# A change to a kernel

A Trainium2 kernel in raw Bass for eight cores. Each change is traced through the code before it is run; then its result is given, and at the end why.

## The inputs

From the reference program:

~~~python
kernel_name = 'mk_prb_d2_jaxref_r8_d1d3a8'
~~~

The reference program's inputs, by name, type and shape, before any split over the cores:

~~~text
L0_attn_x: float32 [4, 1024, 128]
L0_attn_WQ: float32 [128, 128]
L0_attn_WK: float32 [128, 128]
L0_attn_WO: float32 [128, 128]
L0_attn_Winv: float32 [128, 128]
L0_attn_U_b: float32 [128, 64]
L0_attn_V_b: float32 [128, 64]
L0_attn_W_b: float32 [128, 64]
L0_attn_bias_b: float32 [128]
L0_attn_U_t: float32 [128, 64]
L0_attn_V_t: float32 [128, 64]
L0_attn_W_t: float32 [128, 64]
L0_attn_X_t: float32 [128, 64]
L0_attn_bias_t: float32 [128]
L0_attn_alpha_bi: float32 []
L0_attn_alpha_tri: float32 []
L0_ffn_W1: float32 [8, 128, 512]
L0_ffn_b1: float32 [8, 512]
L0_ffn_W2: float32 [8, 256, 128]
L0_ffn_b2: float32 [8, 128]
L0_ffn_Wr: float32 [128, 8]
L0_ffn_br: float32 [8]
L1_attn_c_attn_w: float32 [128, 384]
L1_attn_c_attn_b: float32 [384]
L1_attn_c_proj_w: float32 [128, 128]
L1_attn_c_proj_b: float32 [128]
L1_ffn_w_freq_real: float32 [128, 128]
L1_ffn_w_freq_imag: float32 [128, 128]
L1_ffn_bias: float32 [128]
~~~

## The kernel

This version passes the check below. Parts that the changes do not touch are left out, as marked.

~~~python
from contextlib import ExitStack
import numpy as np
import concourse.bass as bass
from concourse import mybir
F32 = mybir.dt.float32
F32R = mybir.dt.float32r
ALU = mybir.AluOpType
ACT = mybir.ActivationFunctionType
AX = mybir.AxisListType
B, T, D, R = 4, 1024, 128, 64
E, HF = 8, 256
NH, HD = 16, 8
ST = 4
MASK = -10000.0
FAR = -1.0e38
EPS = 1e-5
N_CORES = 8
HALVES = N_CORES // B
P = 128
OWN = T // HALVES
NO = OWN // P
NG = OWN // ST
NTL = NO + 1
TOK = NTL * P
NX = NO + ST
CHUNKS = ((0, 3), (3, 5))
R_AT = (3, 2)
WARM = (10, 0)
LN2_AT = 5
QK_AT = E - 1
X2B = (6, 3)
SCALE = float(np.float32(1) / np.sqrt(np.float32(HD)))
LN1 = (slice(0, 3), slice(3, NX))
KW = 2 * NG + P
HG = 4
GH = NH // HG
KQ = 3 * HD
KM = KQ + 2
PARTS = ("local", "own", "other")
EARLY = dict(ident=P, Wr=E, br=E, desc=E, flag=1, nflag=1, otherm=1, low=2)
# ... lines 41 to 43 left out
def columns(pack):
    at, out = 0, {}
    for name, n in pack.items():
        out[name] = slice(at, at + n)
        at += n
    return out, at
class Chain:
    def __init__(self, eng, sem):
        self.eng, self.sem, self.n = eng, sem, 0
    def __call__(self, ins):
        self.n += 1
        ins.then_inc(self.sem, 1)
        self.eng.wait_ge(self.sem, self.n)
PAIRS = NO // 2
UNITS = HG * PAIRS
PW = 2 * P
SETS = 2 * len(PARTS)
MID = CHUNKS[0][1] * P
PIECES = [[("Q", 0, MID), ("K", 0, MID), ("K", MID, TOK), ("Q", MID, OWN)],
          [("Q", 0, MID), ("K", 0, MID), ("K", MID, TOK), ("Q", MID, OWN)]] + \
         [[("K", 0, OWN), ("K", OWN, TOK), ("Q", 0, OWN)]] * (HG - 2)
KZ = 3
MISC = "VYKMTU"
MB = 6
LEAD_MB = (6, 7, 6, 7, 4, 5, 6, 7, 4, 5, 4, 7, 6, 5)
AB = ((0, 1), (2, 3))
SB = (4, 5)
END_SB = (1, 3, 4, 5)
OB = 7
V_SLOTS = (((2, 5),), ((5, 6), (0, 2)))
EARLY_STEPS = [("K", 0, 0), ("K", 0, 1)]
GAP_STEPS = [("Y", 0, 0), ("V", 0, 0), ("K", 1, 0)]
# ... lines 76 to 99 left out
STEPS = late_steps()
ALL_STEPS = EARLY_STEPS + GAP_STEPS + STEPS
PIECE = {step[1:]: n for n, step in enumerate(s for s in ALL_STEPS if s[0] == "K")}
DVE_PIECE = PIECE[0, 2]
def fill_banks():
    steps = sum(kind in MISC for kind, _, _ in ALL_STEPS)
    order = LEAD_MB + (MB,) * (steps - len(LEAD_MB))
    return [(b, order[:n].count(b)) for n, b in enumerate(order)]
def score_bank(n):
    k = n - UNITS * SETS + 2 * len(END_SB)
    if k < 0:
        return SB[n % len(SB)], n - len(SB)
    return END_SB[k % len(END_SB)], n - len(END_SB) if k >= len(END_SB) - len(SB) else None
FILLS = fill_banks()
FILLS_OF = {b: sum(f[0] == b for f in FILLS) for b in (4, 5, 6, 7)}
SLOTS = 4
class Walk:
    def __init__(self):
        self.before = dict.fromkeys("VKANMSPOTYUF", 0)
    def run(self, do, steps):
        for step in steps:
            do(self, *step)
            self.before[step[0]] += 1
    def fills(self):
        return sum(self.before[k] for k in MISC)
    def misc(self):
        return FILLS[self.fills()][0]
    def of_bank(self):
        return FILLS[self.fills()][1]
    def piece(self):
        return self.before["K"]
def build(nc, a, out):
    with ExitStack() as ctx:
        def sb(name, shape, dt=F32):
            return ctx.enter_context(nc.sbuf_tensor(name, shape, dt))
        def sem(name):
            return ctx.enter_context(nc.semaphore(name))
        banks = ctx.enter_context(nc.psum_tensor("banks", [P, 8, 512], F32))
        bank = [banks[:, i, :] for i in range(8)]
        (early_at, early_n), (pack0_at, pack0_n), (pack1_at, pack1_n) = columns(EARLY), columns(PACK0), columns(PACK1)
        x = sb("x_tok", [P, NX, D])
# ... lines 141 to 143 left out
        e_ = {k: early[:, v] for k, v in early_at.items()}
        w = {k: pack0[:, v] for k, v in pack0_at.items()}
        w1 = {k: pack1[:, v] for k, v in pack1_at.items()}
        ident = e_["ident"]
# ... lines 148 to 150 left out
        xst, gsum = sb("xst", [P, NX, D]), sb("gsum", [P, 3, D])
        ones = sb("ones", [P, 512])
        xnT, z, zs = sb("xnT", [P, TOK]), sb("z", [P, TOK]), sb("zs", [P, TOK])
        carry = sb("carry", [P, 2])
        xh, xl = sb("xh", [P, TOK], F32R), sb("xl", [P, TOK], F32R)
        W1s = sb("W1s", [P, 2 * E, 2 * HF], F32R)
        KE = GH * TOK // (2 * HF)
        W1h, W1l = ([W1s[:, (k * KE + e) if e < KE else 2 * KE + k * (E - KE) + e - KE, :] for e in range(E)]
                    for k in range(2))
        LQ, LK, UB, UTb = sb("LQ", [P, 3 * R]), sb("LK", [P, 4 * R]), sb("UB", [P, D]), sb("UTb", [R + E + 1, D])
# ... lines 161 to 163 left out
        CW = max(hi - lo for lo, hi in CHUNKS) * P
# ... lines 165 to 199 left out
        expert_in = [sem(f"expert_in{e}") for e in range(E)]
        g_chain, d_chain = sem("g_chain"), sem("d_chain")
        g_const, mask_ready = sem("g_const"), sem("mask_ready")
        var_ready, root_ready = sem("var_ready"), sem("root_ready")
        ln_ready, xn_ready, xno_ready, gsum_ready = sem("ln_ready"), sem("xn_ready"), sem("xno_ready"), sem("gsum_ready")
        xT_ps, gT_ps, xT_ready, xl_ready = sem("xT_ps"), sem("gT_ps"), sem("xT_ready"), sem("xl_ready")
        scan_ready, z_ready = sem("scan_ready"), sem("z_ready")
        set1_ps, set1_sb, set2_ps, set2_sb = sem("set1_ps"), sem("set1_sb"), sem("set2_ps"), sem("set2_sb")
        bb_ready, g_ps, g_sb = sem("bb_ready"), sem("g_ps"), sem("g_sb")
        lg_ps, dif_ready, tanh_ready, w9_ready = sem("lg_ps"), sem("dif_ready"), sem("tanh_ready"), sem("w9_ready")
        w9_ps, w9T_ready, lg_used = sem("w9_ps"), sem("w9T_ready"), sem("lg_used")
        r_ps, r_act, r_dve = sem("r_ps"), sem("r_act"), sem("r_dve")
        w1h_ready, w1l_ready, w1l1_ready = sem("w1h_ready"), sem("w1l_ready"), sem("w1l1_ready")
        h_ps, sil_ready, h_used = sem("h_ps"), sem("sil_ready"), sem("h_used")
        y_ps, y_used = sem("y_ps"), sem("y_used")
        xn2_ready, xn2_ps, xn2T_ready, xn2l_ready = sem("xn2_ready"), sem("xn2_ps"), sem("xn2T_ready"), sem("xn2l_ready")
        wreph_ready, wrepl_ready, identr_ready = sem("wreph_ready"), sem("wrepl_ready"), sem("identr_ready")
# ... lines 217 to 227 left out
        def sub(c, t):
            return slice((t - CHUNKS[c][0]) * P, (t - CHUNKS[c][0] + 1) * P)
        def converted(piece):
            if piece == DVE_PIECE:
                return k0_ready, GH
            return qk_ready, piece + (piece < DVE_PIECE)
        def values_of(tile, h):
            lo = (tile * NH + h) * (HD + 1)
            return vall[:, lo:lo + 32]
        def pair(p):
            return slice(p * PW, (p + 1) * PW)
        def misc_full(eng, wk):
            eng.wait_ge(m_ps, wk.fills() + 1)
# ... lines 241 to 248 left out
            def layer1(wk, kind, g, i):
                if kind == "K" and wk.piece() == (PIECE[0, 1] if g == 0 else max(
                        PIECE[g, m] for m, v in enumerate(PIECES[g]) if v[0] == "K")):
                    sp.wait_ge(*converted(wk.piece()))
                    if g >= KZ:
                        sp.wait_ge(s_ps, (g - KZ + 1) * PAIRS * SETS)
                    n = TOK if g else PIECES[0][1][2]
                    for r in range(GH):
                        rows = slice(32 * r, 32 * r + 32)
                        sp.dma_start(kz[g % KZ][rows, r, 0:n].bitcast(F32),
                                     ks[rows, g % 2, 0:n].bitcast(F32)).then_inc(k_rows[g], 16)
# ... lines 260 to 269 left out
        def _(act):
            S = nc.scalar
# ... lines 272 to 276 left out
            def xn2_out(c):
                act.wait_ge(xn2_ps, c + 1)
                S.activation(xn2h[:, cols[c]], bank[X2B[c]][:, 0:width[c]], ACT.Copy).then_inc(xn2h_ready, 1)
            def xn2T_out(c):
                act.wait_ge(xn2l_ready, c + 1)
                S.activation(xn2T[:, cols[c]], bank[X2B[c]][:, 0:width[c]], ACT.Copy).then_inc(xn2T_ready, 1)
            def high(e):
                act.wait_ge(expert_in[e], 16)
                S.activation(W1h[e], experts[:, e, 0:2 * HF], ACT.Copy).then_inc(w1h_ready, 1)
            def xT_out(c):
                act.wait_ge(xl_ready, c + 1)
                S.activation(xnT[:, cols[c]], bank[6 + c][:, 0:width[c]], ACT.Copy).then_inc(xT_ready, 1)
            def xh_out(c):
                act.wait_ge(xT_ps, c + 1)
                S.activation(xh[:, cols[c]], bank[6 + c][:, 0:width[c]], ACT.Copy).then_inc(xh_ready, 1)
            def layer1(wk, kind, g, i):
                if kind == "K":
# ... lines 294 to 307 left out
                    S.activation(hp[piece % SLOTS][:, 0:n], o, ACT.Identity, scale=(lowq[:, :], e_["low"][:, 1:2])[k],
                                 bias=bl[:, k, g:g + 1]).then_inc(hp_ready if piece == DVE_PIECE else m_used[wk.misc()], 1)
                elif kind == "V":
                    misc_full(act, wk)
# ... lines 312 to 318 left out
                elif kind == "S":
# ... lines 320 to 323 left out
                    S.activation(pT[:, n % 8, :], bank[score_bank(n)[0]], ACT.Exp,
                                 bias=e_["otherm"] if PARTS[i // 2] == "other" else 0.0).then_inc(p_ready, 1)
                elif kind == "O":
                    act.wait_ge(p_used, len(PARTS) * (g + 1))
# ... lines 328 to 349 left out
            def others():
                act.wait_ge(ln_ready, 2)
                for t in range(NTL, NX):
                    S.activation(xst[:, t, :], x[:, t, :], ACT.Identity, scale=ln[:, 5, t:t + 1],
                                 bias=ln[:, 6, t:t + 1]).then_inc(xno_ready, 1)
                act.wait_ge(early_in, 16)
                S.activation(identr[:, :], ident, ACT.Copy).then_inc(identr_ready, 1)
            def folded():
                act.wait_ge(set2_ps, 1)
                S.activation(LQ[:, :], bank[6][:, 0:3 * R], ACT.Copy)
                S.activation(LK[:, 0:3 * R], bank[6][:, 3 * R:6 * R], ACT.Copy)
                S.activation(LK[:, 3 * R:4 * R], w["xt"], ACT.Copy)
                S.activation(UB[:, :], bank[6][:, 6 * R:6 * R + D], ACT.Identity, scale=w["al_rows"])
                S.activation(UT, bank[7][0:R, 0:D], ACT.Identity, scale=w["al_tri"][0:R, :])
                S.activation(b2a[0:1, :], bank[7][0:1, D:2 * D], ACT.Copy).then_inc(set2_sb, 1)
            def half_difference():
                act.wait_ge(dif_ready, 1)
                S.activation(gs[:, 3, :], gs[:, 2, :], ACT.Tanh, scale=0.5).then_inc(tanh_ready, 1)
            def routing_out():
                act.wait_ge(small_in, 2 * 16)
                act.wait_ge(w9_ps, 1)
                S.activation(w9T[:, 0:512], bank[6][R:R + E + 1, :], ACT.Copy)
                S.activation(w9T[:, 512:TOK], bank[6][R + 32:R + 32 + E + 1, 0:P], ACT.Copy).then_inc(w9T_ready, 1)
            for c in range(2):
                n = width[c]
                for e in range(E):
# ... lines 376 to 391 left out
                    if e == R_AT[c]:
                        act.wait_ge(r_ps, c * 5 + 1)
                        if c:
                            act.wait_ge(r_dve, 1)
                        S.activation(sa[:, 0:n], bank[6][:, 0:n], ACT.Copy).then_inc(r_act, 1)
                    if e == R_AT[c] + 1:
                        act.wait_ge(r_ps, c * 5 + 3)
                        S.activation(sc[:, 0:n], bank[6][0:R, 0:n], ACT.Copy).then_inc(r_act, 1)
                        if c == 0:
# ... lines 401 to 405 left out
                    if c == 0 and e == E - 1:
# ... lines 407 to 410 left out
                        S.activation(mloc_r[:, :], mloc[:, :], ACT.Copy).then_inc(identr_ready, 1)
                        S.activation(lowq[:, :], e_["low"][:, 0:1], ACT.Copy, scale=SCALE)
                        S.activation(bl[:, 1, :], w1["bqk"][:, HG:2 * HG], ACT.Identity, scale=e_["low"][:, 1:2])
                        S.activation(bqs[:, :], w1["bqk"][:, 0:HG], ACT.Copy, scale=SCALE).then_inc(identr_ready, 1)
                        act.wait_ge(identr_ready, 3)
                        S.activation(bl[:, 0, :], bqs[:, :], ACT.Identity, scale=e_["low"][:, 0:1]).then_inc(identr_ready, 1)
                    if c == 0 and e == 6:
                        act.wait_ge(g_ps, 1)
                        S.activation(aT[:, :, :], bank[7][:, 0:2 * D].rearrange("p (k n) -> p k n", k=2), ACT.Copy,
                                     scale=1.0 / D).then_inc(g_sb, 1)
                    if c == 1 and e == 0:
                        act.wait_ge(g_ps, 2)
                        S.activation(G[:, :], bank[7][:, 2 * D:3 * D], ACT.Copy).then_inc(g_sb, 1)
                    if c == 1 and e == LN2_AT:
                        xn2_out(0)
                    if c == 1 and e == LN2_AT + 1:
                        xn2T_out(0)
                    if c == 1 and e == QK_AT:
                        wk.run(layer1, EARLY_STEPS)
            S.activation(ln[:, 4, 0:1], ones[:, 0:1], ACT.Exp)
            wk.run(layer1, GAP_STEPS)
            xn2_out(1)
# ... lines 433 to 435 left out
        def _(pool):
            G_ = nc.gpsimd
# ... lines 438 to 443 left out
            def root(t, turn):
                pool.wait_ge(var_ready, turn)
                G_.tensor_tensor(ln[:, 2, t], ln[:, 1, t], power[:, t], ALU.pow).then_inc(root_ready, 1)
            def low(e):
                pool.wait_ge(w1h_ready, e + 1)
                G_.tensor_tensor(W1l[e], experts[:, e, 0:2 * HF], W1h[e].bitcast(F32),
                                 ALU.subtract).then_inc(w1l_ready, 1)
            root(LN1[0], 1)
            low(0)
            root(LN1[1], 2)
            pool.wait_ge(xn_ready, 2)
            pool.wait_ge(xno_ready, ST - 1)
            G_.tensor_tensor(gsum[:, 0, :], xst[:, NO, :], xst[:, NO + 1, :], ALU.add)
            link(G_.tensor_tensor(gsum[:, 1, :], xst[:, NO + 2, :], xst[:, NO + 3, :], ALU.add))
            G_.tensor_tensor(gsum[:, 2, :], gsum[:, 0, :], gsum[:, 1, :], ALU.add).then_inc(gsum_ready, 1)
            low(2)
            low(3)
            pool.wait_ge(rcount_in, 16)
            pool.wait_ge(scan_ready, 1)
            G_.tensor_tensor(z[:, 0:OWN], zs[:, 0:OWN], rcount[:, 0:OWN], ALU.mult).then_inc(z_ready, 1)
            for e in range(4, E):
                low(e)
            def masks_transposed():
                G_.memset(mstr[:, :], 0.0)
                link(G_.memset(mloc[:, :], 0.0))
                G_.affine_select(out=mstr[:, :], in_=mstr[:, :], compare_op=ALU.is_ge, fill=MASK,
                                 base=-(ST - 1), pattern=[[1, OWN]], channel_multiplier=-ST)
                link(G_.affine_select(out=mloc[:, :], in_=mloc[:, :], compare_op=ALU.is_ge, fill=MASK,
                                      base=0, pattern=[[1, P]], channel_multiplier=-1))
                for lo, other in ((0, 64), (64, 0)):
                    last = G_.memset(mloc[lo:lo + 64, other:other + 64], FAR)
                link(last)
                pool.sem_inc(mask_ready, 1)
            def clear():
                G_.memset(nm[:, :, :, :, :].bitcast(F32), 0.0)
                G_.memset(vall[:, (2 + NO) * NH * (HD + 1):], 0.0)
                G_.memset(vaug[:, :, :, HD:HD + 1], 1.0).then_inc(mask_ready, 1)
            def masks_clear():
                link(G_.memset(mask1[:, :, :], 0.0))
            def masks_global():
                G_.affine_select(out=mask1[:, :, 0:NG], in_=mask1[:, :, 0:NG], compare_op=ALU.is_ge, fill=MASK,
                                 base=-(ST - 1), pattern=[[P, NO], [-ST, NG]], channel_multiplier=1)
                pool.wait_ge(early_in, 16)
                G_.tensor_tensor(mask1[:, :, NG:2 * NG], ones[:, 0:NO * NG].rearrange("p (t k) -> p t k", t=NO),
                                 e_["otherm"].unsqueeze(2).broadcast_to([P, NO, NG]), ALU.mult)
            def masks_local():
                link(G_.affine_select(out=mask1[:, :, 2 * NG:KW], in_=mask1[:, :, 2 * NG:KW], compare_op=ALU.is_ge,
                                      fill=MASK, base=0, pattern=[[0, NO], [-1, P]], channel_multiplier=1))
                for lo, other in ((0, 64), (64, 0)):
                    last = G_.memset(mask1[lo:lo + 64, :, 2 * NG + other:2 * NG + other + 64], FAR)
                link(last)
                pool.sem_inc(mask_ready, 1)
            def weights_low():
                pool.wait_ge(wreph_ready, 1)
                G_.tensor_tensor(wrepl[:, :, :, :], wrep, wreph[:, :, :, :].bitcast(F32),
                                 ALU.subtract).then_inc(wrepl_ready, 1)
# ... lines 500 to 506 left out
            def layer1(wk, kind, g, i):
                if kind == "K" and wk.piece() != DVE_PIECE:
                    side, lo, hi = PIECES[g][i]
                    piece, n = wk.piece(), hi - lo
                    halves = kt[piece % SLOTS][:, 0:n], hp[piece % SLOTS][:, 0:n]
                    pool.wait_ge(m_used[wk.misc()], wk.of_bank() + 1)
                    if g >= 2 and side == "K":
                        pool.wait_ge(k_rows[g - 2], 16 * GH)
                    dst = qs[:, g, lo:hi] if side == "Q" else ks[:, g % 2, lo:hi]
                    G_.tensor_tensor(dst, halves[0], halves[1].bitcast(F32), ALU.subtract).then_inc(qk_ready, 1)
# ... lines 517 to 525 left out
        def _(dve):
            link = Chain(dve, d_chain)
            V = nc.vector
            def variance(t):
                even, odd = stats[:, t, 1], stats[:, t, 4]
                mean, var, s0, s1 = (ln[:, k, t] for k in (0, 1, 3, 4))
                V.tensor_tensor(s0, even, odd, ALU.add)
                V.tensor_tensor(s1, even, odd, ALU.subtract)
                link(V.tensor_tensor(var, stats[:, t, 2], stats[:, t, 5], ALU.add))
                V.tensor_scalar(mean, s0, 0.5, None, ALU.mult)
                V.tensor_scalar(var, var, 1.0 / D, EPS, ALU.mult, ALU.add)
                link(V.tensor_tensor(s1, s1, s1, ALU.mult))
                V.scalar_tensor_tensor(out=var, in0=s1, scalar=0.25, in1=var, op0=ALU.mult,
                                       op1=ALU.add).then_inc(var_ready, 1)
            def inverse_sd(t, turn):
                mean, var, r, s0, rstd, nmr = (ln[:, k, t] for k in (0, 1, 2, 3, 5, 6))
                dve.wait_ge(root_ready, turn)
                link(V.tensor_tensor(s0, r, r, ALU.mult))
                link(V.scalar_tensor_tensor(out=s0, in0=s0, scalar=-0.5, in1=var, op0=ALU.mult, op1=ALU.mult))
                link(V.scalar_tensor_tensor(out=rstd, in0=s0, scalar=1.5, in1=r, op0=ALU.add, op1=ALU.mult))
                if turn == 2:
                    link(V.scalar_tensor_tensor(out=nmr, in0=mean, scalar=-1.0, in1=rstd, op0=ALU.mult, op1=ALU.mult))
            def normalise(dst, t):
                return V.tensor_scalar(dst[:, t, :], x[:, t, :], ln[:, 0, t:t + 1], ln[:, 5, t:t + 1],
                                       ALU.subtract, ALU.mult)
            def statistics(lo, hi):
                for t in range(lo, hi):
                    last = V.bn_stats(stats[:, t, :], x[:, t, :])
                return last
            def normalise1(c):
                inverse_sd(LN1[c], c + 1)
                dve.sem_inc(ln_ready, 1)
                for t in range(*CHUNKS[c]):
                    last = normalise(xst, t)
                last.then_inc(xn_ready, 1)
            def x_low(c):
                dve.wait_ge(xh_ready, c + 1)
                V.tensor_tensor(xl[:, cols[c]], bank[6 + c][:, 0:width[c]], xh[:, cols[c]].bitcast(F32),
                                ALU.subtract).then_inc(xl_ready, 1)
# ... lines 565 to 576 left out
            def best_one():
                dve.wait_ge(lg_ps, 2)
                dve.wait_ge(early_in, 16)
                link(V.tensor_tensor(lg[:, :, :], bank[5][:, 3 * D:3 * D + NTL * E].rearrange("p (t e) -> p t e", t=NTL),
                                     e_["br"].unsqueeze(1).broadcast_to(wide), ALU.add))
                dve.sem_inc(lg_used, 1)
                top(lg[:, :, :], gt[:, 0, :, :], gs[:, 0, :], gs[:, 3, :])
            def second_best():
                link(V.scalar_tensor_tensor(out=gt[:, 1, :, :], in0=gt[:, 0, :, :], scalar=-3.0e38, in1=lg[:, :, :],
                                            op0=ALU.mult, op1=ALU.add))
                top(gt[:, 1, :, :], gt[:, 2, :, :], gs[:, 1, :], gs[:, 3, :])
                V.tensor_tensor(gs[:, 2, :], gs[:, 1, :], gs[:, 0, :], ALU.subtract).then_inc(dif_ready, 1)
            wide = [P, NTL, E]
            def top(logits, hot, best, tmp):
                link(V.tensor_reduce(best, logits, AX.X, ALU.max))
                link(V.tensor_tensor(hot, logits, best.unsqueeze(2).broadcast_to(wide), ALU.is_equal))
                link(V.tensor_tensor(hot, hot, e_["desc"].unsqueeze(1).broadcast_to(wide), ALU.mult))
                link(V.tensor_reduce(tmp, hot, AX.X, ALU.max))
                link(V.tensor_tensor(hot, hot, tmp.unsqueeze(2).broadcast_to(wide), ALU.is_equal))
            def running_sums():
                dve.wait_ge(gT_ps, 1)
                dve.wait_ge(g_const, 1)
                link(V.tensor_tensor_scan(zs[:, OWN:TOK], ones[:, 0:NG], bank[5][:, 0:P], 0.0, ALU.mult, ALU.add))
                link(V.tensor_tensor(carry[:, 0:1], zs[:, TOK - 1:TOK], e_["flag"], ALU.mult))
                V.tensor_tensor_scan(zs[:, 0:OWN], ones[:, 0:OWN], xnT[:, 0:OWN], carry[:, 0:1],
                                     ALU.mult, ALU.add).then_inc(scan_ready, 1)
                dve.wait_ge(scan_ready, 1)
                link(V.tensor_tensor(carry[:, 1:2], zs[:, OWN - 1:OWN], e_["nflag"], ALU.mult))
                dve.wait_ge(rcount_in, 16)
                V.scalar_tensor_tensor(out=z[:, OWN:TOK], in0=zs[:, OWN:TOK], scalar=carry[:, 1:2],
                                       in1=rcount[:, OWN:TOK], op0=ALU.add, op1=ALU.mult).then_inc(z_ready, 1)
            def routing():
                dve.wait_ge(tanh_ready, 1)
                V.tensor_scalar(gs[:, 0, :], gs[:, 3, :], -0.5, 0.5, ALU.mult, ALU.add)
                link(V.tensor_scalar(gs[:, 1, :], gs[:, 3, :], 0.5, 0.5, ALU.mult, ALU.add))
                V.tensor_tensor(gt[:, 0, :, :], gt[:, 0, :, :], gs[:, 0, :].unsqueeze(2).broadcast_to(wide), ALU.mult)
                link(V.tensor_tensor(gt[:, 2, :, :], gt[:, 2, :, :], gs[:, 1, :].unsqueeze(2).broadcast_to(wide), ALU.mult))
                V.tensor_tensor(w9[:, :, 1:E + 1], gt[:, 0, :, :], gt[:, 2, :, :], ALU.add).then_inc(w9_ready, 1)
            def statistics2(c, lo, hi):
                dve.wait_ge(y_used, c * E + E)
                return statistics(lo, hi)
            def normalise2(c):
                for t in range(*CHUNKS[c]):
                    last = normalise(xn2, t)
                last.then_inc(xn2_ready, 1)
            def tokens_low(c):
                dve.wait_ge(xn2h_ready, c + 1)
                V.tensor_tensor(xn2l[:, cols[c]], bank[X2B[c]][:, 0:width[c]], xn2h[:, cols[c]].bitcast(F32),
                                ALU.subtract).then_inc(xn2l_ready, 1)
            def weigh(c, e):
                k = c * E + e
                dve.wait_ge(w9_ready, 1)
                dve.wait_ge(y_ps, k + 1)
                if k:
                    dve.wait_ge(y_used, k)
                for t in range(*CHUNKS[c]):
                    last = V.scalar_tensor_tensor(out=x[:, t, :], in0=bank[4 + e % 2][:, sub(c, t)],
                                                  scalar=w9[:, t, e + 1:e + 2], in1=x[:, t, :],
                                                  op0=ALU.mult, op1=ALU.add)
                last.then_inc(y_used, 1)
            for c, (lo, hi) in enumerate(CHUNKS):
                n = width[c]
                for e in range(E):
                    for j in range(2):
                        u = c * 2 * E + 2 * e + j
                        dve.wait_ge(sil_ready, u + 1)
                        if u == 4:
                            dve.wait_ge(y_ps, 1)
                        V.scalar_tensor_tensor(out=actT[:, e % 2, j, 0:n], in0=bank[2 * (u % 2) + 1][:, 0:n],
                                               scalar=b1[:, 2 + j, e:e + 1], in1=sil[:, u % 2, 0:n],
                                               op0=ALU.add, op1=ALU.mult).then_inc(h_used, 1)
                        if u == 1:
                            x_low(1)
                        if u == 1:
                            best_one()
                        if u == 3:
                            running_sums()
                            second_best()
                    if c == 0 and e == 2:
                        routing()
                        weigh(0, 0)
                    if e == R_AT[c]:
                        dve.wait_ge(r_ps, c * 5 + 2)
                        dve.wait_ge(r_act, c * 2 + 1)
                        V.tensor_tensor(sB[:, 0:n], sa[:, 0:n], bank[7][:, 0:n], ALU.mult).then_inc(r_dve, 1)
                    if e == R_AT[c] + 1:
                        dve.wait_ge(r_ps, c * 5 + 4)
                        dve.wait_ge(r_act, c * 2 + 2)
                        V.tensor_tensor(tc[:, 0:n], sc[:, 0:n], bank[7][0:R, 0:n], ALU.mult).then_inc(r_dve, 1)
                        dve.wait_ge(r_dve, c * 4 + 2)
                        V.tensor_tensor(tri[:, cols[c]], tc[:, 0:n], bank[7][R:2 * R, 0:n], ALU.mult).then_inc(r_dve, 1)
                    if e == R_AT[c] + 2:
                        dve.wait_ge(r_ps, c * 5 + 5)
                        dve.wait_ge(y_used, c * E + e - 1)
                        V.tensor_tensor(x[:, lo:hi, :], x[:, lo:hi, :],
                                        bank[7][:, 0:n].rearrange("p (t d) -> p t d", d=D), ALU.add).then_inc(r_dve, 1)
                        dve.wait_ge(r_dve, c * 4 + 4)
                    if c * E + e >= 2:
                        weigh(*((c, e - 1) if e else (0, E - 1)))
                    if c and e == 0:
                        statistics2(0, 0, 1)
                    if c and e == 1:
                        link(statistics2(0, 1, CHUNKS[0][1]))
                    if c and e == LN2_AT - 3:
                        variance(slice(*CHUNKS[0]))
# ... lines 682 to 688 left out
            def layer1(wk, kind, g, i):
                if kind == "K" and wk.piece() == DVE_PIECE:
# ... lines 691 to 693 left out
                    for r in range(GH):
                        rows = slice(32 * r, 32 * r + 32)
                        V.scalar_tensor_tensor(out=kz[0][rows, r, lo:hi], in0=bank[wk.misc()][rows, 0:n],
                                                      scalar=w1["bqk"][rows, HG + g:HG + g + 1],
                                                      in1=hp[DVE_PIECE % SLOTS][rows, 0:n].bitcast(F32),
                                                      op0=ALU.add, op1=ALU.subtract).then_inc(k0_ready, 1)
                    dve.wait_ge(k0_ready, GH)
                    dve.sem_inc(m_used[wk.misc()], 1)
                elif kind == "Y":
                    lo, hi = CHUNKS[0] if i == 0 else (CHUNKS[1][0], NO)
                    misc_full(dve, wk)
                    V.tensor_tensor(x[:, lo:hi, :], x[:, lo:hi, :],
                                    bank[wk.misc()][:, 0:(hi - lo) * D].rearrange("p (t d) -> p t d", d=D),
                                    ALU.add).then_inc(m_used[wk.misc()], 1)
                    added.append((m_used[wk.misc()], wk.of_bank() + 1))
                elif kind == "A":
# ... lines 710 to 722 left out
                elif kind == "N":
                    top4 = mx[:, g % 2, :, :]
                    hi, lo = nm[:, g % 2, :, :, KQ], nm[:, g % 2, :, :, KQ + 1]
                    dve.wait_ge(a_used, 2 * GH * (g + 1))
                    V.tensor_scalar(hi, top4, -1.0, None, ALU.mult).then_inc(n_hi, 1)
                    dve.wait_ge(n_hi, g + 1)
                    V.scalar_tensor_tensor(out=lo, in0=top4, scalar=-1.0, in1=hi.bitcast(F32),
                                           op0=ALU.mult, op1=ALU.subtract).then_inc(n_ready, 1)
                elif kind == "M":
                    misc_full(dve, wk)
                    if g >= 2:
                        dve.wait_ge(s_ps, SETS * (g - 1))
                    V.tensor_tensor(qm[:, g % 2, :], bank[wk.misc()][:, 0:PW],
                                    qs[:, g // PAIRS, pair(g % PAIRS)].bitcast(F32), ALU.add).then_inc(qm_ready, 1)
                    dve.wait_ge(qm_ready, g + 1)
                    dve.sem_inc(m_used[wk.misc()], 1)
                elif kind == "T":
# ... lines 740 to 745 left out
                    V.tensor_tensor(on[:, 2 * p:2 * p + 2, heads * GH * HD:(heads + 1) * GH * HD]
                                    .rearrange("p t (r e) -> p t r e", r=GH),
                                    sums[:, :, :, 0:HD], inv.broadcast_to([P, 2, GH, HD]),
                                    ALU.mult).then_inc(m_used[wk.misc()], 1)
                elif kind == "F":
                    tiles = slice(2 * g, 2 * g + 2)
# ... lines 752 to 754 left out
                    V.tensor_tensor(x[:, tiles, :], x[:, tiles, :],
                                    bank[AB[g][0]][:, 0:PW].rearrange("p (t d) -> p t d", d=D),
                                    ALU.add).then_inc(out_ready, 1)
            added, wk = [], Walk()
            wk.run(layer1, EARLY_STEPS)
# ... lines 760 to 767 left out
        def _(pe):
            def mm(o, l, r_, first=True, last=True, **k):
                return pe.matmul(o, l, r_, start=first, stop=last, **k)
            cos, sin, nsin = (w1["dft"][:, k * D:(k + 1) * D] for k in range(3))
            real, imag = (w1["wf"][:, k * D:(k + 1) * D] for k in range(2))
            def transposes1(c):
                pe.wait_ge(xn_ready, c + 1)
                for t in range(*CHUNKS[c]):
                    last = pe.transpose(bank[6 + c][:, sub(c, t)], xst[:, t, :], ident)
                last.then_inc(xT_ps, 1)
            def warm_up(n):
                for _ in range(n):
                    mm(bank[3], kz0[:, 0, 0:P], kz0[:, 0, 0:512])
# ... lines 781 to 786 left out
            mm(bank[4][:, R:2 * R], w["Winv"], w["vb"][:, 0:R])
            pe.transpose(bank[4][:, 2 * R:2 * R + D], w["WO"], ident).then_inc(set1_ps, 1)
            warm_up(WARM[1])
            def logits(c):
                pe.wait_ge(xT_ready, c + 1)
                for t in range(*CHUNKS[c]):
                    last = mm(bank[5][:, 3 * D + t * E:3 * D + (t + 1) * E], xnT[:, t * P:(t + 1) * P], e_["Wr"])
                last.then_inc(lg_ps, 1)
            def folded():
                pe.wait_ge(xl_ready, 2)
                pe.wait_ge(set1_sb, 1)
                pe.wait_ge(bb_ready, 2)
                mm(bank[6][:, 0:3 * R], w["WQ"], w["vb"])
                mm(bank[6][:, 3 * R:6 * R], w["WK"], w["wb"])
                mm(bank[6][:, 6 * R:6 * R + D], w["ub"], woT[:, :])
                mm(bank[7][0:R, 0:D], w["ut"], woT[:, :])
                mm(bank[7][0:1, D:2 * D], bb[:, 1:2], woT[:, :]).then_inc(set2_ps, 1)
            def others_sum():
                pe.wait_ge(gsum_ready, 1)
                pe.wait_ge(lg_used, 1)
                pe.transpose(bank[5][:, 0:P], gsum[:, 2, :], ident).then_inc(gT_ps, 1)
            def hidden(c, e):
                n = width[c]
                pe.wait_ge(*((w1l1_ready, 1) if e == 1 else (w1l_ready, e + 1 - (e > 1))))
                for j in range(2):
                    u = c * 2 * E + 2 * e + j
                    if u >= 2:
                        pe.wait_ge(h_used, u - 1)
                    for half in range(2):
                        o, hcols = bank[2 * (u % 2) + half][:, 0:n], slice(half * HF + j * P, half * HF + (j + 1) * P)
                        mm(o, W1h[e][:, hcols], xh[:, cols[c]], True, False)
                        mm(o, W1h[e][:, hcols], xl[:, cols[c]], False, False)
                        last = mm(o, W1l[e][:, hcols], xh[:, cols[c]], False, True)
                    last.then_inc(h_ps, 1)
            def down(c, e):
                lo, hi = CHUNKS[c]
                pe.wait_ge(h_used, c * 2 * E + 2 * e + 2)
                if c * E + e >= 2:
                    pe.wait_ge(y_used, c * E + e - 1)
                for t in range(lo, hi):
                    for j in range(2):
                        last = mm(bank[4 + e % 2][:, sub(c, t)], actT[:, e % 2, j, sub(c, t)],
                                  experts[:, e, 2 * HF + j * D:2 * HF + (j + 1) * D], j == 0, j == 1)
                last.then_inc(y_ps, 1)
            def transposes2(c):
                pe.wait_ge(xn2_ready, c + 1)
                if c == 0:
                    pe.wait_ge(r_act, 4)
                for t in range(*CHUNKS[c]):
                    last = pe.transpose(bank[X2B[c]][:, sub(c, t)], xn2[:, t, :], ident)
                last.then_inc(xn2_ps, 1)
            def layer1(wk, kind, g, i):
                heads, p = g // PAIRS, g % PAIRS
                tiles = [slice(k * P, (k + 1) * P) for k in range(NO)]
                if kind in MISC:
                    if wk.of_bank():
                        pe.wait_ge(m_used[wk.misc()], wk.of_bank())
                    elif wk.misc() in SB:
                        pe.wait_ge(y_used, 2 * E)
                    o = bank[wk.misc()]
                if kind == "K":
# ... lines 848 to 947 left out
                elif kind == "Y":
                    lo, hi = CHUNKS[0] if i == 0 else (CHUNKS[1][0], NO)
                    if i == 0:
                        pe.wait_ge(g_sb, 2)
                    pe.wait_ge(xn2T_ready, i + 1)
                    for t in range(lo, hi):
# ... lines 954 to 969 left out
            for c, (lo, hi) in enumerate(CHUNKS):
                n, xc, zc = width[c], xnT[:, cols[c]], z[:, cols[c]]
                pe.wait_ge(xl_ready, c + 1)
                for e in range(E):
                    hidden(c, e)
                    if c == 0 and e < 2:
                        logits(e)
                    if c == 0 and e == 0:
                        transposes1(1)
                    if e == R_AT[c]:
                        if c == 0:
                            pe.wait_ge(set2_sb, 1)
                            pe.wait_ge(z_ready, 2)
                        else:
                            pe.wait_ge(r_dve, 4)
                            pe.wait_ge(g_sb, 2)
                        mm(bank[6][:, 0:n], LQ[:, 0:2 * R], xc).then_inc(r_ps, 1)
                        mm(bank[7][:, 0:n], LK[:, 0:2 * R], zc).then_inc(r_ps, 1)
                    if e == R_AT[c] + 1:
                        pe.wait_ge(r_act, c * 2 + 1)
                        mm(bank[6][0:R, 0:n], LQ[:, 2 * R:3 * R], xc).then_inc(r_ps, 1)
                        if c == 0:
                            pe.wait_ge(w9_ready, 1)
                            for t in range(NTL):
                                row, at = (R, t * P) if t < 4 else (R + 32, 0)
                                last = mm(bank[6][row:row + E + 1, at:at + P], w9[:, t, :], ident)
                            last.then_inc(w9_ps, 1)
                        pe.wait_ge(r_dve, c * 4 + 1)
                        mm(bank[7][:, 0:n], LK[:, 2 * R:4 * R], zc).then_inc(r_ps, 1)
                    if e == R_AT[c] + 2:
                        if c == 0:
                            pe.wait_ge(w9T_ready, 1)
                        pe.wait_ge(r_dve, c * 4 + 3)
                        for t in range(lo, hi):
                            s = sub(c, t)
                            mm(bank[7][:, s], sB[:, s], UB[:, :], True, False)
                            last = mm(bank[7][:, s], triw[:, t * P:(t + 1) * P], UTb[:, :], False, True)
                        last.then_inc(r_ps, 1)
                    if c == 1 and e == QK_AT:
                        pe.wait_ge(r_dve, 8)
                        pe.wait_ge(xn2T_ready, 1)
                        pe.wait_ge(wrepl_ready, 1)
                        wk.run(layer1, EARLY_STEPS)
                    if c == 0 and e == 2:
                        pe.wait_ge(scan_ready, 1)
                    if c == 0 and e == 1:
                        pe.wait_ge(set1_sb, 1)
                    if e or c:
                        down(*((c, e - 1) if e else (0, E - 1)))
                    if c == 0 and e == 1:
                        others_sum()
                        folded()
                    if c == 0 and e == 6:
                        pe.wait_ge(pack1_in, 16)
                        pe.wait_ge(r_dve, 4)
                        mm(bank[7][:, 0:D], real, cos, True, False)
                        mm(bank[7][:, 0:D], imag, sin, False, True)
                        mm(bank[7][:, D:2 * D], imag, cos, True, False)
                        mm(bank[7][:, D:2 * D], real, nsin, False, True).then_inc(g_ps, 1)
                    if c == 0 and e == 7:
                        pe.wait_ge(g_sb, 1)
                        mm(bank[7][:, 2 * D:3 * D], aT[:, 0, :], cos, True, False)
                        mm(bank[7][:, 2 * D:3 * D], aT[:, 1, :], nsin, False, True).then_inc(g_ps, 1)
                    if c == 1 and e == LN2_AT:
                        transposes2(0)
            down(1, E - 1)
# ... lines 1036 to 1039 left out
def constants(half):
    k = np.arange(P)
    low = np.zeros((P, 2))
# ... lines 1043 to 1047 left out
    made = dict(ident=np.eye(P), desc=np.tile(np.arange(E, 0, -1), (P, 1)), flag=np.full((P, 1), half),
                nflag=np.full((P, 1), 1 - half), otherm=np.full((P, 1), 0.0 if half else MASK), low=low,
                dft=np.concatenate([np.cos(angle), np.sin(angle), -np.sin(angle)], 1),
                rcount=np.tile(np.concatenate([own, other]), (P, 1)))
    return {n: np.ascontiguousarray(v, np.float32) for n, v in made.items()}
def spread(v):
    v = v.reshape(v.shape[:-1] + (NH, HD))
    hole = np.zeros(v.shape[:-1] + (32 - KQ,), np.float32)
    return np.concatenate([v, v, v, hole], -1)
def kernel(**inputs):
# ... lines 1058 to 1064 left out
    def rows(v, n=1):
        return np.broadcast_to(np.asarray(v).reshape(1, -1), (P, np.asarray(v).size))
    def join(pack, parts):
        got = [np.asarray(parts[n], np.float32).reshape(P, -1) for n in pack]
        assert [g.shape[1] for g in got] == list(pack.values())
        return np.ascontiguousarray(np.concatenate(got, 1))
# ... lines 1071 to 1084 left out
    bias2 = np.stack([np.tile(l1["c_proj_b"], 2), np.tile(sp["bias"], 2)])
    maps = []
    for core in range(N_CORES):
# ... lines 1088 to 1098 left out
    args = {n[:-5]: nc.dram_tensor(n, v.shape, mybir.dt.from_np(v.dtype), kind="ExternalInput").ap()
            for n, v in maps[0].items()}
    out = nc.dram_tensor("out_dram", (P, NO, D), F32, kind="ExternalOutput").ap()
# ... lines 1102 to 1104 left out
    for core in range(N_CORES):
# ... lines 1106 to 1109 left out
~~~

## The check

Each version is built for the chip and then run in the instruction-level simulator with its race detector on. The run must end, and the outputs must be finite and agree with the reference within bounds. A version can fail by a data race, a semaphore race, a deadlock, NaN or inf, wrong values, a read of memory that it has not written, or a refusal by the build. The simulator fills memory that was never written with NaN and refuses most reads of bytes that still belong to an earlier tile. The race detector takes semaphore waits and drains, with what follows from them, as order. Queue order serves between TensorE's matmuls and transposes, except in the row-tile case below; on another engine it does not order a compute instruction's write after an earlier compute instruction's read, whatever the distance. It also counts as data races, when nothing orders them, two engines on one PSUM bank and 32-partition quadrant, reads included; two matmuls from different row tiles of one tiling mode into one bank and quadrant; and two Pool instructions in which different Q7 cores both read or both write the same 16 partitions, the cores being counted from each operand's start partition. A wait on an engine's compute instruction covers its earlier compute instructions. Most reads of SBUF or PSUM bytes last written under another tensor's name are refused, padding included.

## Change 1, to the kernel above

~~~diff
--- before.py
+++ after.py
@@ -24,7 +24,7 @@
 TOK = NTL * P
 NX = NO + ST
 CHUNKS = ((0, 3), (3, 5))
-R_AT = (3, 2)
+R_AT = (4, 2)
 WARM = (10, 0)
 LN2_AT = 5
 QK_AT = E - 1
@@ -203,7 +203,7 @@
         var_ready, root_ready = sem("var_ready"), sem("root_ready")
         ln_ready, xn_ready, xno_ready, gsum_ready = sem("ln_ready"), sem("xn_ready"), sem("xno_ready"), sem("gsum_ready")
         xT_ps, gT_ps, xT_ready, xl_ready = sem("xT_ps"), sem("gT_ps"), sem("xT_ready"), sem("xl_ready")
-        scan_ready, z_ready = sem("scan_ready"), sem("z_ready")
+        carry_ready, scan_ready, z_ready = sem("carry_ready"), sem("scan_ready"), sem("z_ready")
         set1_ps, set1_sb, set2_ps, set2_sb = sem("set1_ps"), sem("set1_sb"), sem("set2_ps"), sem("set2_sb")
         bb_ready, g_ps, g_sb = sem("bb_ready"), sem("g_ps"), sem("g_sb")
         lg_ps, dif_ready, tanh_ready, w9_ready = sem("lg_ps"), sem("dif_ready"), sem("tanh_ready"), sem("w9_ready")
@@ -414,11 +414,11 @@
                         S.activation(bqs[:, :], w1["bqk"][:, 0:HG], ACT.Copy, scale=SCALE).then_inc(identr_ready, 1)
                         act.wait_ge(identr_ready, 3)
                         S.activation(bl[:, 0, :], bqs[:, :], ACT.Identity, scale=e_["low"][:, 0:1]).then_inc(identr_ready, 1)
-                    if c == 0 and e == 6:
+                    if c == 0 and e == 7:
                         act.wait_ge(g_ps, 1)
                         S.activation(aT[:, :, :], bank[7][:, 0:2 * D].rearrange("p (k n) -> p k n", k=2), ACT.Copy,
                                      scale=1.0 / D).then_inc(g_sb, 1)
-                    if c == 1 and e == 0:
+                    if c == 1 and e == 1:
                         act.wait_ge(g_ps, 2)
                         S.activation(G[:, :], bank[7][:, 2 * D:3 * D], ACT.Copy).then_inc(g_sb, 1)
                     if c == 1 and e == LN2_AT:
@@ -456,12 +456,12 @@
             G_.tensor_tensor(gsum[:, 0, :], xst[:, NO, :], xst[:, NO + 1, :], ALU.add)
             link(G_.tensor_tensor(gsum[:, 1, :], xst[:, NO + 2, :], xst[:, NO + 3, :], ALU.add))
             G_.tensor_tensor(gsum[:, 2, :], gsum[:, 0, :], gsum[:, 1, :], ALU.add).then_inc(gsum_ready, 1)
-            low(2)
-            low(3)
+            for e in range(2, 6):
+                low(e)
             pool.wait_ge(rcount_in, 16)
             pool.wait_ge(scan_ready, 1)
             G_.tensor_tensor(z[:, 0:OWN], zs[:, 0:OWN], rcount[:, 0:OWN], ALU.mult).then_inc(z_ready, 1)
-            for e in range(4, E):
+            for e in range(6, E):
                 low(e)
             def masks_transposed():
                 G_.memset(mstr[:, :], 0.0)
@@ -593,13 +593,16 @@
                 link(V.tensor_tensor(hot, hot, e_["desc"].unsqueeze(1).broadcast_to(wide), ALU.mult))
                 link(V.tensor_reduce(tmp, hot, AX.X, ALU.max))
                 link(V.tensor_tensor(hot, hot, tmp.unsqueeze(2).broadcast_to(wide), ALU.is_equal))
-            def running_sums():
+            def others_sums():
                 dve.wait_ge(gT_ps, 1)
                 dve.wait_ge(g_const, 1)
-                link(V.tensor_tensor_scan(zs[:, OWN:TOK], ones[:, 0:NG], bank[5][:, 0:P], 0.0, ALU.mult, ALU.add))
-                link(V.tensor_tensor(carry[:, 0:1], zs[:, TOK - 1:TOK], e_["flag"], ALU.mult))
+                link(V.tensor_tensor_scan(zs[:, OWN:TOK], ones[:, 0:NG], bank[7][:, 0:P], 0.0, ALU.mult, ALU.add))
+                V.tensor_tensor(carry[:, 0:1], zs[:, TOK - 1:TOK], e_["flag"], ALU.mult).then_inc(carry_ready, 1)
+            def own_sums():
+                dve.wait_ge(carry_ready, 1)
                 V.tensor_tensor_scan(zs[:, 0:OWN], ones[:, 0:OWN], xnT[:, 0:OWN], carry[:, 0:1],
                                      ALU.mult, ALU.add).then_inc(scan_ready, 1)
+            def others_mean():
                 dve.wait_ge(scan_ready, 1)
                 link(V.tensor_tensor(carry[:, 1:2], zs[:, OWN - 1:OWN], e_["nflag"], ALU.mult))
                 dve.wait_ge(rcount_in, 16)
@@ -640,21 +643,30 @@
                     for j in range(2):
                         u = c * 2 * E + 2 * e + j
                         dve.wait_ge(sil_ready, u + 1)
-                        if u == 4:
-                            dve.wait_ge(y_ps, 1)
+                        if j == 0 and c * E + e >= 2:
+                            dve.wait_ge(y_ps, c * E + e - 1)
                         V.scalar_tensor_tensor(out=actT[:, e % 2, j, 0:n], in0=bank[2 * (u % 2) + 1][:, 0:n],
                                                scalar=b1[:, 2 + j, e:e + 1], in1=sil[:, u % 2, 0:n],
                                                op0=ALU.add, op1=ALU.mult).then_inc(h_used, 1)
                         if u == 1:
                             x_low(1)
-                        if u == 1:
+                        if u == 3:
                             best_one()
-                        if u == 3:
-                            running_sums()
+                        if u == 5:
                             second_best()
-                    if c == 0 and e == 2:
-                        routing()
-                        weigh(0, 0)
+                        if u == 6:
+                            others_sums()
+                        if u == 7:
+                            routing()
+                            weigh(0, 0)
+                            weigh(0, 1)
+                        if u == 8:
+                            own_sums()
+                            weigh(0, 2)
+                        if u == 9:
+                            others_mean()
+                    if c * E + e >= 4:
+                        weigh(*((c, e - 1) if e else (0, E - 1)))
                     if e == R_AT[c]:
                         dve.wait_ge(r_ps, c * 5 + 2)
                         dve.wait_ge(r_act, c * 2 + 1)
@@ -667,12 +679,10 @@
                         V.tensor_tensor(tri[:, cols[c]], tc[:, 0:n], bank[7][R:2 * R, 0:n], ALU.mult).then_inc(r_dve, 1)
                     if e == R_AT[c] + 2:
                         dve.wait_ge(r_ps, c * 5 + 5)
-                        dve.wait_ge(y_used, c * E + e - 1)
+                        dve.wait_ge(y_used, c * E + e)
                         V.tensor_tensor(x[:, lo:hi, :], x[:, lo:hi, :],
                                         bank[7][:, 0:n].rearrange("p (t d) -> p t d", d=D), ALU.add).then_inc(r_dve, 1)
                         dve.wait_ge(r_dve, c * 4 + 4)
-                    if c * E + e >= 2:
-                        weigh(*((c, e - 1) if e else (0, E - 1)))
                     if c and e == 0:
                         statistics2(0, 0, 1)
                     if c and e == 1:
@@ -803,8 +813,8 @@
                 mm(bank[7][0:1, D:2 * D], bb[:, 1:2], woT[:, :]).then_inc(set2_ps, 1)
             def others_sum():
                 pe.wait_ge(gsum_ready, 1)
-                pe.wait_ge(lg_used, 1)
-                pe.transpose(bank[5][:, 0:P], gsum[:, 2, :], ident).then_inc(gT_ps, 1)
+                pe.wait_ge(set2_sb, 1)
+                pe.transpose(bank[7][:, 0:P], gsum[:, 2, :], ident).then_inc(gT_ps, 1)
             def hidden(c, e):
                 n = width[c]
                 pe.wait_ge(*((w1l1_ready, 1) if e == 1 else (w1l_ready, e + 1 - (e > 1))))
@@ -976,15 +986,6 @@
                         logits(e)
                     if c == 0 and e == 0:
                         transposes1(1)
-                    if e == R_AT[c]:
-                        if c == 0:
-                            pe.wait_ge(set2_sb, 1)
-                            pe.wait_ge(z_ready, 2)
-                        else:
-                            pe.wait_ge(r_dve, 4)
-                            pe.wait_ge(g_sb, 2)
-                        mm(bank[6][:, 0:n], LQ[:, 0:2 * R], xc).then_inc(r_ps, 1)
-                        mm(bank[7][:, 0:n], LK[:, 0:2 * R], zc).then_inc(r_ps, 1)
                     if e == R_AT[c] + 1:
                         pe.wait_ge(r_act, c * 2 + 1)
                         mm(bank[6][0:R, 0:n], LQ[:, 2 * R:3 * R], xc).then_inc(r_ps, 1)
@@ -1010,23 +1011,33 @@
                         pe.wait_ge(xn2T_ready, 1)
                         pe.wait_ge(wrepl_ready, 1)
                         wk.run(layer1, EARLY_STEPS)
-                    if c == 0 and e == 2:
-                        pe.wait_ge(scan_ready, 1)
                     if c == 0 and e == 1:
                         pe.wait_ge(set1_sb, 1)
+                    if c == 0 and e == 2:
+                        pe.wait_ge(lg_used, 1)
                     if e or c:
                         down(*((c, e - 1) if e else (0, E - 1)))
+                    if e == R_AT[c]:
+                        if c == 0:
+                            pe.wait_ge(set2_sb, 1)
+                            pe.wait_ge(z_ready, 2)
+                        else:
+                            pe.wait_ge(r_dve, 4)
+                            pe.wait_ge(g_sb, 2)
+                        mm(bank[6][:, 0:n], LQ[:, 0:2 * R], xc).then_inc(r_ps, 1)
+                        mm(bank[7][:, 0:n], LK[:, 0:2 * R], zc).then_inc(r_ps, 1)
                     if c == 0 and e == 1:
+                        folded()
+                    if c == 0 and e == 2:
                         others_sum()
-                        folded()
-                    if c == 0 and e == 6:
+                    if c == 0 and e == 7:
                         pe.wait_ge(pack1_in, 16)
                         pe.wait_ge(r_dve, 4)
                         mm(bank[7][:, 0:D], real, cos, True, False)
                         mm(bank[7][:, 0:D], imag, sin, False, True)
                         mm(bank[7][:, D:2 * D], imag, cos, True, False)
                         mm(bank[7][:, D:2 * D], real, nsin, False, True).then_inc(g_ps, 1)
-                    if c == 0 and e == 7:
+                    if c == 1 and e == 0:
                         pe.wait_ge(g_sb, 1)
                         mm(bank[7][:, 2 * D:3 * D], aT[:, 0, :], cos, True, False)
                         mm(bank[7][:, 2 * D:3 * D], aT[:, 1, :], nsin, False, True).then_inc(g_ps, 1)
~~~

### Trace

1. The hunks in order.
- `R_AT` becomes (4, 2): the places of the low-rank branch on three engines, chunk 0.
- New semaphore `carry_ready`.
- ACT: the `aT` copy moves to (0, 7) and the `G` copy to (1, 1); bank 7, `g_ps`, `g_sb`.
- Pool: `low(2)` to `low(5)` come before the `z` product, 6 and 7 after it.
- DVE: `running_sums` is split into `others_sums` (bank 7, `carry_ready`), `own_sums` and `others_mean`.
- DVE loop: a `y_ps` wait for every expert from the third; best_one at u=3, second_best at 5, others_sums at 6, routing and two weighs at 7, own_sums and weigh(0,2) at 8, others_mean at 9; later weighs sit before the branch; `y_used` wait +1.
- PE: `others_sum` goes to bank 7 at e=2 behind `set2_sb`; the first two branch matmuls follow `down`; the `scan_ready` wait goes; `lg_used` moves to e=2; DFT products move to (0,7) and (1,0).

2. PE order for chunk 0 by hand.
- e=0: hidden, logits(0), transposes1(1).
- e=1: hidden, logits(1), `set1_sb`, down(0,0), folded.
- e=2: hidden, `lg_used`, down(0,1), others_sum.
- e=3: hidden, down(0,2).
- e=4: hidden, down(0,3), branch matmuls 1 and 2.
- e=5: hidden, branch 3, w9, branch 4, down(0,4).
- e=6: hidden, branch 5, down(0,5).
- e=7: hidden, down(0,6), DFT.

3. Bank 5. logits write columns 384 to 423 and best_one reads them on DVE. Can down(0,1), writing columns 0 to 383 of bank 5, meet that read? The PSUM page of the Trainium skill makes any same bank and quadrant overlap a collision. PE waits `lg_used` 1 before down(0,1), and `dve.sem_inc(lg_used, 1)` follows a `link` on the read. best_one now runs after u=3, which needs only hidden(0,1); `lg_ps` 2 needs `xT_ready` 2, behind x_low(1) at u=1. No cycle.

4. Bank 7 and the moved transpose. Earlier readers: x_low(1) on DVE; xh_out(1), xT_out(1) and folded on ACT. PE folded writes bank 7 after `xl_ready` 2 and after logits(1), which waited `xT_ready` 2. The transpose waits `set2_sb` 1, and ACT's increment there follows its bank 7 reads. The next PE write is branch matmul 2, behind `z_ready` 2. One of those increments is DVE's own in others_mean, after the linked scan of bank 7. The scan has one PSUM input, with `ones` in SBUF, as the VectorE rule allows. The removed `scan_ready` wait guarded bank 5 only, which the scan no longer reads.

5. Carry. `carry[:, 0:1]` is written with `carry_ready` and waited on before own_sums uses it as a scalar; others_mean waits `scan_ready`, then links `carry[:, 1:2]`. `zs[:, OWN:TOK]` was linked at u=6. `xnT` is ordered through `gT_ps`, since PE had waited `xT_ready` 2 earlier. `early_in` was waited in best_one at u=3. `z_ready` reaches 2 only with both increments, and no wait asks for 1.

6. `actT` slots. u=4 waits `y_ps` 1 (down(0,0)), u=6 waits 2, u=8 waits 3, u=16 waits 7, u=18 waits 8. Does some `down` come too late? down(0,1) needs `h_used` 4 and `lg_used`, both by u=3. down(0,2) needs `h_used` 6 and `y_used` 1. hidden(0,3) stands before it and needs at most `h_used` 6, so u=6 and u=7 get their products and weigh(0,0) runs. Before u=8 the wait for 3 is then met. down(0,3) needs `y_used` 2, from weigh(0,1) at u=7.

7. Weighs against the branch. At e=4 DVE does weigh(0,2) at u=8, then weigh(0,3), needing `y_ps` 4: PE now issues down(0,3) before the branch, whose `z_ready` 2 is satisfied by u=9. At e=5 weigh(0,4) needs down(0,4), behind PE's `r_dve` 1; that came at DVE e=4. At e=6 weigh(0,5) needs down(0,5), behind `r_dve` 3, given at e=5. The addition then waits `y_used` 6, exactly weighs 0 to 5. Chunk 1, e=2: weigh(1,1) needs `y_ps` 10, before the branch. e=3: weigh(1,2) needs 11, behind `r_dve` 5 from e=2. e=4: weigh(1,3) makes `y_used` 12, and the wait is 8+4=12. x is ordered: `r_dve` is waited after the addition, and weigh waits `y_used` k.

8. DFT. PE at (0,7) waits `r_dve` 4, set by DVE at e=6; ACT copies aT at e=7 on `g_ps` 1. PE at (1,0) waits `g_sb` 1, and ACT passes that without needing chunk 1. ACT copies G at (1,1) on `g_ps` 2. PE waits `g_sb` 2 at (1,2), after hidden(1,2) and down(1,1). Bank 7 passes PE, ACT, PE, ACT, PE, each step under a wait. statistics2(0,0,1) at (1,0) needs `y_used` 8, and weigh(0,7) stands earlier in that trip.

9. Pool. Does `z` now wait on something behind it? low(5) needs `w1h_ready` 6, from ACT's high(5). The calls of high are in left-out lines. ACT's branch copy at e=4 waits `r_ps` 1, hence `z`, so high(5) has to come before that block. hidden(0,4) needs four low counts (0, 2, 3, 4), all ahead of `z`; hidden(0,5) needs five, also ahead. Nothing printed places high(5) late.

10. Other ACT calls in left-out lines: folded and half_difference. Their callers are not printed. folded must come before the silu of u=6, because others_sum waits `set2_sb` ahead of hidden(0,3). half_difference must come after the silu of u=5, because `dif_ready` now follows DVE's u=5. Such placements fit the old flow, where routing followed u=5, but the printed lines fix neither. w9 itself is ready at u=7, ahead of PE e=5; routing_out's caller is left out as well.

11. Accumulator banks 4 and 5. down(0,2) into bank 4 waits `y_used` 1, down(0,3) into bank 5 waits 2, and so on; each equals the weigh that reads that bank. The later weighs delay PE but leave the counts right.

12. Weighing. The printed semaphores close without a cycle, and the bank handoffs are each under a wait. The riskiest new access is the scan's read of `bank[7][:, 0:P]`, closed by `pe.wait_ge(set2_sb, 1)` before it and `pe.wait_ge(z_ready, 2)` after. The remaining risk is a deadlock through ACT's unprinted calls. The forecast is a pass.

Verdict before the run: it passes the check (chance of passing: 77 in 100).

### Result

The version passed the check. It also gave the right result on a Trainium2 chip.

## Why change 1 passed

A near version failed with a data race:

~~~text
RaceCondition: Single-core race (core 0)
READ(x_tok) without proper synchronization with prior op WRITE(x_tok) which is DVE instruction #93, but this READ is only synchronized with DVE instructions through #90.
Prior Instruction I-801 : DVE TensorScalarPtr wait:S[y_used]>=5 out=[dt.float32@x_tok_set:[[1024, 128], [1, 128]]] in=[dt.float32@banks_set+2560:[[4096, 128], [1, 128]], dt.float32@w9_set+6:[[45, 128], [1, 1]], dt.float32@x_tok_set:[[1024, 128], [1, 128]]] op0=AluOpType.mult reverse0=False op1=AluOpType.add reverse1=False apply_transpose=False is_tensor_scalar_addr=False is_scalar_tensor_tensor=True is_tensor_tensor_scan=False negate_second_output=False 
[cut]
~~~

From that version to this one:

~~~diff
--- before.py
+++ after.py
@@ -680,5 +680,5 @@
                     if e == R_AT[c] + 2:
                         dve.wait_ge(r_ps, c * 5 + 5)
-                        dve.wait_ge(y_used, c * E + e - 1)
+                        dve.wait_ge(y_used, c * E + e)
                         V.tensor_tensor(x[:, lo:hi, :], x[:, lo:hi, :],
                                         bank[7][:, 0:n].rearrange("p (t d) -> p t d", d=D), ALU.add).then_inc(r_dve, 1)
~~~

The place most easily broken is the branch addition into `x[:, lo:hi, :]` at `e == R_AT[c] + 2`. The change moves the general `weigh` ahead of it in the same trip.

With `R_AT[0]` = 4 this is e = 6. `weigh(0, 5)` has then been issued and its last instruction raises `y_used` to 6. The addition reads and rewrites those x tiles, so it needs 6, and `dve.wait_ge(y_used, c * E + e)` asks for 0 + 6. In chunk 1, e = 4, `weigh(1, 3)` makes 12 and the wait asks for 8 + 4.

The near version asked for one less. Its message names a write that itself waited `S[y_used]>=5`, reads `banks_set+2560` (bank 5, 5 × 512) and scales by `w9_set+6`: tile 0 of `weigh(0, 5)`. The unsynchronised reader is cut off, but it is the addition: it is the next instruction to read that tile, and its wait is the only line that differs.

The deciding rule, from the VectorE page and matched by the message, is that queue order does not make a same-engine read after write safe.

In the kernel before the change the addition stood before that trip's `weigh`. At e = 5 only four weighs preceded it, so `c * E + e - 1` = 4 sufficed.

The trace in hindsight. The forecast was right. Step 7 decided the point that the near version gets wrong: "The addition then waits `y_used` 6, exactly weighs 0 to 5", and 8+4=12 for chunk 1; both recount correctly. Step 12 named the bank 7 scan as riskiest, while the near version broke at the `y_used` wait. 

Steps 9 and 10 rested on left-out ACT lines, the callers of `high`, `folded`, `half_difference` and `routing_out`. The pass settles their doubt: no deadlock arises from those placements. The chip gave the right result as well.

To carry over. When an accumulation into a buffer is moved ahead of another read-modify-write of that buffer on VectorE, recount the semaphore value the later one waits for, since it must cover the newly preceding instruction.
